# A change to a kernel

A Trainium2 kernel in raw Bass. Each change is traced through the code before it is run; then its result is given, and at the end why.

## The inputs

From the reference program:

~~~python
kernel_name = 'mk_seq_preln_d1_jaxref_r8_9fd931'
~~~

The reference program's inputs, by name, type and shape:

~~~text
L0_attn_x: float32 [16, 256, 128]
L0_attn_W_kv: float32 [128, 32]
L0_attn_g_kv: float32 [32]
L0_attn_W_kdec: float32 [32, 128]
L0_attn_W_vdec: float32 [32, 128]
L0_attn_W_q: float32 [128, 64]
L0_attn_W_qdec: float32 [64, 128]
L0_attn_W_krope: float32 [128, 512]
L0_attn_W_qrope: float32 [64, 512]
L0_attn_W_o: float32 [128, 128]
L0_ffn_phi_w: float32 [2048, 128]
L0_ffn_phi_b: float32 [2048]
L0_ffn_expert_w: float32 [64, 128, 128]
L0_ffn_expert_b: float32 [64, 128]
~~~

## The kernel

This version passes the check below. Parts that the changes do not touch are left out, as marked.

~~~python
import concourse.bass as bass
from concourse import mybir
from contextlib import ExitStack
F32 = mybir.dt.float32
F32R = mybir.dt.float32r
BF16 = mybir.dt.bfloat16
F16 = mybir.dt.float16
ALU = mybir.AluOpType
ACT = mybir.ActivationFunctionType
AX = mybir.AxisListType
BATCH, T, D = 16, 256, 128
HEADS, HD, ROPE = 16, 8, 32
QR, KVR = 64, 32
SCALE = float(HD + ROPE) ** -0.5
GROUPS, PER = 4, 4
EXPERTS, SLOTS = 64, 32
NS = EXPERTS * SLOTS
HALF, HALF_E = NS // 2, EXPERTS // 2
TILES = BATCH * T // 128
LN_EPS, RMS_EPS = 1e-5, 1e-6
CLIP_LOW, CLIP_HIGH = -33000.0, 65000.0
ROWS = 96
# ... lines 23 to 26 left out
def wait(eng, sem, value):
    if isinstance(value, int) and value <= 0:
        return
    eng.wait_ge(sem, value)
class Chain:
    def __init__(self, eng, sem):
        self.eng, self.sem, self.per, self.n, self.base = eng, sem, None, 0, 0
# ... lines 34 to 45 left out
def layer_kernel(nc, x, w_qkv, w_k, w_q, w_kcv, w_qc, g_kv, w_o, phi_t, phi_b, exp_w, exp_b,
                 c_ident, c_rope, c_mask, c_ones, c_same, c_dshift, c_cshift, c_expert,
                 content_d, rope_d, max_d, out):
    with ExitStack() as stack:
        def sb(name, shape, dt=F32):
            return stack.enter_context(nc.sbuf_tensor(name, shape, dt))
        x2 = sb("x2", [128, TILES, D])
# ... lines 53 to 55 left out
        ident = sb("ident", [128, 128])
# ... lines 57 to 59 left out
        md, mdT = sb("md", [128, ROWS]), sb("mdT", [ROWS, 2, 128], F32R)
        den, rden = sb("den_d", [128, HALF_E]), sb("rden_d", [128, 2, HALF_E])
# ... lines 62 to 66 left out
        mcT, yt, shift_c, same, mc = attention_and_dispatch(
            nc, stack, x, w_qkv, w_k, w_q, w_kcv, w_qc, g_kv, w_o, phi_t, phi_b, exp_w, exp_b,
            c_ident, c_rope, c_mask, c_same, c_dshift, c_cshift, c_expert, content_d, rope_d, x2,
            xn2, xT2h, xT2l, ident, raw, high, low, e, md, mdT, den, rden, even)
        combine(nc, x2, even, xT2h, xT2l, ident, raw, high, low, mcT, yt, shift_c, same, mc, out)
def attention_and_dispatch(nc, outer, x, w_qkv, w_k, w_q, w_kcv, w_qc, g_kv, w_o, phi_t, phi_b,
                           exp_w, exp_b, c_ident, c_rope, c_mask, c_same, c_dshift, c_cshift,
                           c_expert, content_d, rope_d, x2, xn2, xT2h, xT2l, ident, raw, high, low,
                           e, md, mdT, den_d, rden_d, even):
    with ExitStack() as stack, ExitStack() as first:
        def sb(name, shape, dt=F32):
            return first.enter_context(nc.sbuf_tensor(name, shape, dt))
        def pb(name, shape, dt=F32):
            return stack.enter_context(nc.psum_tensor(name, shape, dt))
        def sem(name):
            return stack.enter_context(nc.semaphore(name))
        prod = [sb(f"prod{i}", [128, 2, 2, T]) for i in range(2)]
        early = prod[1][:, :, :, :].rearrange("p a b t -> p (a b t)")
        craw = early[:, 0:384].rearrange("p (a c) -> p a c", a=3)
# ... lines 86 to 88 left out
        wqkv = sb("wqkv", [128, QR + KVR])
# ... lines 90 to 93 left out
        rope = sb("rope", [128, 2, T])
        maskf = sb("maskf", [128, 128])
        ident16, identb = sb("ident16", [128, 128], F16), sb("identb", [128, 128], BF16)
        mask = sb("mask", [128, 2, 128], BF16)
        differ, last = sb("differ", [128, 128]), sb("last", [1, 128])
# ... lines 99 to 116 left out
        qs = [sb(f"qs{i}", [128, HEADS, T], F16) for i in range(2)]
        ks = [sb(f"ks{i}", [128, HEADS, T], F16) for i in range(2)]
# ... lines 119 to 121 left out
        vp = [sb(f"vp{i}", [128, 2, 2, 8, 32]) for i in range(2)]
        accs = sb("accs", [128, 2 * T])
        rden, outn, outT = sb("rden", [128, 32]), sb("outn", [128, 2 * D]), sb("outT", [128, T])
        def late(name, shape, dt=F32):
            return outer.enter_context(nc.sbuf_tensor(name, shape, dt))
        first.close()
# ... lines 128 to 132 left out
        def later(name, shape, dt=F32):
            return stack.enter_context(nc.sbuf_tensor(name, shape, dt))
# ... lines 135 to 146 left out
        pre, post = pb("pre", [128, 512]), pb("post", [128, 512])
        content_raw = craw[:, 0, :].rearrange("p (g e c d) -> p e d g c", g=GROUPS, e=2, c=2)
        def content_order(tile):
            return tile[:, :].rearrange("p (e d g c) -> p e d g c", e=2, d=HD, g=GROUPS)
        AHEAD = 13
        def proj_of(n):
            return acc if n < AHEAD and n % 2 else proj
        lat = pre[:, 0:2 * KVR]
        max_at = [post[0:8, 0:128].bitcast(F16), pre[0:8, 0:128].bitcast(F16)]
        latents_cast, latents_ready = sem("latents_cast"), sem("latents_ready")
        first_loaded, loaded, x_first = sem("first_loaded"), sem("weights_loaded"), sem("x_first")
# ... lines 158 to 163 stand in the diff
        def pairs(stack):
            return stack[96:128, :, :].rearrange("p h t -> p (h t)").bitcast(F32)
        c_set, weights_ready = sem("chain_setup"), sem("weights_ready")
        c_ln1, mom1, rstd1_ready, nb1_ready = (sem("chain_ln1"), sem("moments1"), sem("rstd1"),
                                               sem("nb1"))
        c_ln2, mom2, rstd2_ready, nb2_ready = (sem("chain_ln2"), sem("moments2"), sem("rstd2"),
                                               sem("nb2"))
        var_ready, var2_ready, skv_ready = sem("var_ready"), sem("var2_ready"), sem("skv_ready")
        xn_ready, xT_ps, xTh_ready, xTl_ready = (sem("xn_ready"), sem("xT_ps"), sem("xTh_ready"),
                                                 sem("xTl_ready"))
        qh_ready, ql_ready = sem("qh_ready"), sem("ql_ready")
# ... lines 175 to 177 left out
        proj_done, proj_read = sem("proj_done"), sem("proj_read")
# ... lines 179 to 207 left out
        ew_in, d_filled, d_cast, c_in = (sem("ew_in"), sem("d_filled"), sem("d_cast"),
# ... lines 209 to 219 left out
        xs_ready, den_sum, c_ex = sem("xs_ready"), sem("d_chain_den"), sem("d_chain_ex")
        sv_ready, sr_ready = sem("sv_ready"), sem("sr_ready")
        x_ps, sx_ready, th_ready, th_ps, thT_ready, d_y_ps, d_y_ready = (
            sem("x_ps"), sem("sx_ready"), sem("th_ready"), sem("th_ps"), sem("thT_ready"),
            sem("d_y_ps"), sem("d_y_ready"))
        xs = raw
        TILE_STEPS = 2 * TILES + 3
        WITH = [(LAST - 1, 2), (LAST - 1, 6), (LAST - 1, 7)] + [(LAST, s) for s in range(8)]
        def tile_at(k, s):
            return WITH.index((k, s)) if (k, s) in WITH else None
        def made(u, lag):
# ... lines 231 to 237 stand in the diff
                step(k, k % 2, {lead: 0 <= k + lead < BATCH for lead in range(-3, 4)})
        def weighed(s):
            return (-1, s + 2) if s < 6 else (0, s - 6)
        LATE = (6,)
        def unit_heads(u):
            for e in range(2):
                g = 2 * (u % 2) + e
                yield g, e, 8 * (u // 4) + 2 * g + (u // 2) % 2
        CONTENT = 4
        PHI_AT = [(BATCH - 2, 5), (BATCH - 2, 7), (BATCH - 1, 1), (BATCH - 1, 3)]
        def phi_chunk(k, s):
            return PHI_AT.index((k, s)) if (k, s) in PHI_AT else None
        CHUNKS = [(0, 0), (0, 1), (1, 0), (1, 1), None, (0, 2), (0, 3), (1, 2), (1, 3)]
        AT_SLOT = [(1, 5), (1, 6), (1, 7), (1, 8), (2, 0), (2, 1), (2, 2), (2, 3)]
        with nc.Block() as block:
# ... lines 253 to 266 stand in the diff
                    sp.dma_start(wo[64 * half:64 * half + 64, :],
                                 w_o.rearrange("(g e c) n -> e g c n", g=GROUPS, e=2)[half]
                                 ).then_inc(loaded, 16)
                sp.dma_start(x2[:, 4:10, :], x_v[:, 4:10, :]).then_inc(x_rest, 16)
                sp.dma_start(x2[:, 10:, :], x_v[:, 10:, :]).then_inc(x_rest, 16)
                def step(k, par, has):
                    nxt = 1 - par
                    def rope_at(p, side, part):
                        return rope_d[p, side, part].rearrange("p n -> (p n)").rearrange(
                            "(e r g n) -> e r g n", e=2, r=ROPE, g=GROUPS)
                    def send(p, half, side, buf, part, sent):
                        sp.dma_start(rope_at(p, side, part)[half].rearrange("r g n -> g r n"),
                                     buf[:, :]).then_inc(sent, 16)
                    def send_hi(b, p, half, side):
                        wait(sp, rope_hi, 4 * b + 2 * half + side + 1)
                        send(p, half, side, rh[side][half], 0, hi_out[side][half])
                    def send_lo(b, p, half, side):
                        wait(sp, rope_lo, 4 * b + 2 * half + side + 1)
                        send(p, half, side, rl[side][half], 1, lo_out[side][half])
                    def fetch(b, p, half):
                        heads = slice(8 * half, 8 * half + 8)
                        arrived = stack_in[half][p]
                        def rotated(side, part):
                            out_done = (hi_out, lo_out)[part][side][half]
                            wait(sp, out_done, 16 * (b + 1))
                            dst = (ks[p], qs[p])[side]
                            src = rope_at(p, side, part)[half]
                            for r in ((0, 64), (32,), (0, 32), (64,))[2 * side + part]:
                                sp.dma_start(dst[r:r + 32, heads, :].rearrange(
                                                 "p h t -> p (h t)"),
                                             src.rearrange("r g n -> r (g n)")
# ... lines 298 to 301 left out
                        wait(sp, content_out, 32 * (b + 1))
                        for side, dst, parts in ((0, ks[p], (0, 1, 0)), (1, qs[p], (0, 0, 1))):
                            for i, part in enumerate(parts):
                                src = content_d[p, part].rearrange("p n -> (p n)").rearrange(
                                        "(s e d n) -> s e d n", s=2, e=2, d=HD)[1 - side, half]
                                sp.dma_start(dst[96 + 8 * i:104 + 8 * i, heads, :].rearrange(
                                                 "p h t -> p (h t)"),
                                             src).then_inc(arrived, 16)
                        rotated(1, 1)
                    if has[1]:
                        send_lo(k + 1, nxt, 0, 0)
                        send_hi(k + 1, nxt, 0, 1)
                        wait(sp, content_lo, k + 2)
                        for part, buf in ((0, ch), (1, cl)):
                            sp.dma_start(content_d[nxt, part].rearrange("p n -> (p n)").rearrange(
                                             "(s p t) -> p s t", s=2, p=128),
                                         buf[:, :].rearrange("p (s t) -> p s t", s=2)
# ... lines 319 to 326 stand in the diff
                        send_lo(k + 1, nxt, 1, 0)
                    if has[1]:
                        send_hi(k + 1, nxt, 1, 1)
                        send_lo(k + 1, nxt, 1, 1)
                        wait(sp, st_done, 8 * k)
                        fetch(k + 1, nxt, 1)
                    if has[2]:
                        send_hi(k + 2, par, 0, 0)
                    if k == 0:
                        sp.wait_ge(weights_ready, 1)
                        sp.dma_start(raw[:, :], phi_t).then_inc(phi_in, 16)
                        sp.dma_start(bias[:, :], phi_b.unsqueeze(0)).then_inc(phi_in, 16)
                    if k == BATCH:
                        sp.wait_ge(phi_ps, 4)
                        sp.dma_start(raw[0:ROWS, HALF:], c_dshift).then_inc(shift_in, 16)
                steps(step)
                sp.wait_ge(xT2l_ready, BATCH)
                sp.dma_start(same[:, :], c_same).then_inc(c_in, 16)
                sp.dma_start(rawc[:, :], c_cshift).then_inc(c_in, 16)
                sp.dma_start(ew[:, :, :], exp_w.rearrange("n d h -> d n h")).then_inc(ew_in, 16)
                by_place = exp_b.rearrange("(c i) h -> i c h", i=4)
                for i in range(4):
                    sp.dma_start(eb[32 * i:32 * i + 32, :, :], by_place[i].unsqueeze(0)
                                 .broadcast_to([32, NCH, D])).then_inc(eb_in, 16)
                sp.wait_ge(shift_in, 16)
            @block.gpsimd
            def _(pool):
# ... lines 354 to 367 stand in the diff
                        w = e[:, (u - 2) % 4, :].rearrange("p (n s) -> p n s", s=SLOTS)
                        pool.tensor_tensor(w, w, rden_d[:, u % 2, :].unsqueeze(2)
                                           .broadcast_to([128, HALF_E, SLOTS]),
                                           ALU.mult).then_inc(scaled, 1)
                def step(k, par, has):
                    def inverse_root(dst, src, ready, done, turn):
                        wait(pool, ready, turn)
                        pool.tensor_tensor(dst[:, :], src[:, :], power[:, :],
                                           ALU.pow).then_inc(done, 1)
                    def causal(s):
                        lead, u = weighed(s)
# ... lines 379 to 383 left out
                        pool.affine_select(out=diag, in_=diag, compare_op=ALU.is_ge, fill=0.0,
                                           base=0, pattern=[[0, 4], [1, 128]],
                                           channel_multiplier=-1).then_inc(masked, 1)
                    def add(b, side, half):
                        turn = 4 * b + 2 * half + side
                        wait(pool, proj_read, 9 * b + (5 * half + 2 * side + 2))
                        wait(pool, rope_lo, turn - 1)
                        pool.tensor_tensor(rot[side][:, :].rearrange("p (c t) -> p c t", c=2),
                                           prod[side][:, :, 0, :], prod[side][:, :, 1, :],
                                           ALU.add).then_inc(rope_sum, 1)
                    def rest(b, side, half):
                        turn = 4 * b + 2 * half + side
                        wait(pool, rope_hi, turn + 1)
# ... lines 397 to 415 stand in the diff
                            add(k + 1, 0, 1)
                        if s == 4 and has[1]:
                            add(k + 1, 1, 1)
                        if s == 6 and has[2]:
                            add(k + 2, 0, 0)
                        causal(s)
                        if s == 1 and has[1]:
                            wait(pool, content_hi, k + 2)
                            wait(pool, content_out, 32 * (k + 1))
                            pool.tensor_tensor(cl[:, :], cf[:, :], ch[:, :],
# ... lines 426 to 439 left out
                pool.memset(mcm[:, :, SLOTS:], 0.0).then_inc(late_filled, 1)
                pool.memset(power_d[:, :], -0.5).then_inc(late_filled, 1)
                pool.wait_ge(late_filled, 2)
                for u in range(len(WITH), TILE_STEPS):
                    tile(u)
                for half in range(2):
                    pool.wait_ge(sv_ready, half + 1)
                    pool.tensor_tensor(sr[:, half, :], sv[:, half, :], power_d[:, :],
                                       ALU.pow).then_inc(sr_ready, 1)
            @block.scalar
# ... lines 450 to 471 stand in the diff
                    if u == 0:
                        act.wait_ge(shift_in, 16)
                        act.activation(shift, raw[0:ROWS, HALF:], ACT.Copy).then_inc(d_cast, 1)
                    if made(u, 1):
                        b = (u - 1) % 2
                        act.wait_ge(md_ps, u)
                        wait(act, shifted, u - 2)
                        act.activation(mdT[:, b, :], turn_md, ACT.Copy).then_inc(mdT_ready, 1)
                        act.wait_ge(shifted, u)
                        wait(act, summed, u - 4)
# ... lines 482 to 488 left out
                def step(k, par, has):
# ... lines 490 to 505 left out
                    def maxima_out(b, p, half):
# ... lines 507 to 512 left out
                        act.dma_start(qs[p][120:121, 8 * half:8 * half + 8, :],
                                      mT[half][:, :]).then_inc(m_in, 16)
                    def normalise(dst, b, scale, shift, ready, done):
                        wait(act, ready, b + 1)
                        for i in range(2):
                            ins = act.activation(dst(i), x2[:, 2 * b + i, :], ACT.Identity,
                                                 bias=shift[:, i:i + 1], scale=scale[:, i:i + 1])
                        ins.then_inc(done, 1)
                    for s in range(8):
# ... lines 522 to 557 left out
                        if k == -2 and s == 1:
                            prepare()
                        if s == 3 and has[1]:
                            rotary_hi(k + 1, 0, 1)
                        if s == 3 and has[2]:
                            wait(act, lat_ps, k + 3)
                            wait(act, proj_done, 9 * (k + 1))
                            act.activation(lq[par][:, :], pre[:, T:2 * T],
                                           ACT.Copy).then_inc(qh_ready, 1)
                            wait(act, rkv_ready, k + 2)
                            for i in range(2):
# ... lines 569 to 574 stand in the diff
                        if s == 5 and has[2]:
                            wait(act, rkv_ready, k + 3)
                            wait(act, ql_ready, k + 3)
                            wait(act, kvT_ps, k + 2)
                            for i in range(2):
                                ins = act.activation(
                                    kvn[:, i], lat[:, KVR * i:KVR * i + KVR].unsqueeze(1)
# ... lines 582 to 587 stand in the diff
                            wait(act, kvT_ps, k + 3)
# ... lines 589 to 594 stand in the diff
                                           ACT.Copy).then_inc(xT2h_ready, 1)
                        if s == 7 and has[1]:
                            wait(act, v_ps, k + 2)
                            wait(act, pv_done, 4 * k)
                            for c in range(2):
                                ins = act.activation(
                                    vp[1 - par][:, :, c, :, 16 * c:16 * c + 8],
                                    pre[:, T:].rearrange("p (i c h d) -> p i c h d", i=2, c=2,
                                                         h=8)[:, :, c], ACT.Copy)
                            ins.then_inc(v_ready, 1)
                        if s == 7 and has[2]:
# ... lines 606 to 655 left out
            def _(dve):
                def keys_content():
                    setup = Chain(dve, c_set)
                    dve.wait_ge(few_loaded, 16 * 8)
                    for part, order in ((0, "p e d g c"), (1, "p c e g d")):
                        src = craw[:, 1 + part, :].rearrange("p (g e c d) -> " + order, g=GROUPS,
                                                             e=2, c=2)
                        dst = cgain[:, part, :].rearrange(
                            "p (e d g c) -> p e d g c" if part == 0 else "p (c e g d) -> p c e g d",
                            e=2, g=GROUPS, c=2)
                        for c in range(2):
                            at = (slice(None),) * 4 + (c,) if part == 0 else (slice(None), c)
                            ins = dve.tensor_scalar(dst[at], src[at], gain[:, 0:1],
                                                    float(KVR) ** 0.5, ALU.mult, ALU.mult)
                    setup.link(ins)
                    setup.link(dve.tensor_copy(wkcv[:, :, :], cgain[:, :, :]))
                    for r in (32, 96):
                        ins = dve.tensor_tensor(wkcv[r:r + 32, :, :], cgain[r:r + 32, :, :],
                                                wkcv[r:r + 32, :, :].bitcast(F32), ALU.subtract)
                    ins.then_inc(weights_ready, 1)
                    dve.wait_ge(weights_ready, 1)
                def rotary_weights():
                    dve.wait_ge(wk_cast, 1)
                    dve.tensor_tensor(wkl, raw[:, 0:1024], wkh.bitcast(F32),
                                      ALU.subtract).then_inc(wk_ready, 1)
                    dve.wait_ge(wq_cast, 1)
                    dve.tensor_tensor(wql, raw[:, 1024:], wqh.bitcast(F32),
# ... lines 683 to 696 stand in the diff
                        if made(u, 2):
                            dve.wait_ge(den_sum, u - 1)
                            wait(dve, scaled, u - 3)
                            dve.reciprocal(rden_d[:, u % 2, :], den_d[:, :]).then_inc(e_sums, 1)
                    if made(u, 0):
                        lg = logits_of(u)
                        dve.wait_ge(lg_done, u + 1)
                        wait(dve, md_ps, u)
                        dve.tensor_reduce(md[:, 0:HALF_E],
                                          lg.rearrange("p (n s) -> p n s", s=SLOTS), AX.X,
                                          ALU.max).then_inc(md_ready, 1)
# ... lines 708 to 754 left out
                def step(k, par, has):
# ... lines 756 to 768 left out
                    def rotate(s):
# ... lines 770 to 776 left out
                        dve.tensor_tensor(prod[side][:, c % 2],
                                          proj_of(9 * b + m).rearrange("p (a t) -> p a t", a=2),
                                          rope[:, :, :], ALU.mult).then_inc(proj_read, 1)
                    def stats_of(b, stats, chain):
                        for i in range(2):
                            ins = dve.bn_stats(stats[:, i, :], x2[:, 2 * b + i, :])
# ... lines 783 to 793 left out
                        dve.scalar_tensor_tensor(nb[:, :], moments[:, :, 0], -1.0, rstd[:, :],
                                                 ALU.mult, ALU.mult).then_inc(done, 1)
                    for s in range(8):
                        if s != 0 and has[0]:
                            maxima(s)
                        if s == 4 and has[2]:
                            wait(dve, qh_ready, k + 3)
                            wait(dve, ssum_ready, k + 3)
                            dve.tensor_tensor(lq[par][64:128, :], pre[64:128, T:2 * T],
                                              lq[par][64:128, :].bitcast(F32),
                                              ALU.subtract).then_inc(ql_ready, 1)
# ... lines 805 to 812 stand in the diff
                            wait(dve, o_ps, k - 1)
                            heads = post[:, :].rearrange("p (h a) -> p h a", a=16)
                            dve.reciprocal(rden[:, :], heads[:, :, HD:HD + 1].rearrange(
                                "p h a -> p (h a)")).then_inc(den_ready, 1)
                            wait(dve, oT_ps, k - 2)
                            wait(dve, den_ready, k - 1)
                            dve.tensor_tensor(outn[:, :].rearrange("p (h d) -> p h d", d=HD),
                                              heads[:, :, 0:HD], rden[:, :].unsqueeze(2)
                                              .broadcast_to([128, 32, HD]),
                                              ALU.mult).then_inc(outn_ready, 1)
                        if s == 0 and has[0]:
                            maxima(s)
                        if s == 3 and has[-2]:
                            moments_of(k - 2, stats2, c_ln2, moments2, mom2, var2, var2_ready)
                        rotate(s)
                        if s == 1 and has[2]:
                            wait(dve, xTh_ready, k + 3)
                            dve.tensor_tensor(xTl[:, :], pre[:, 0:T], xTh[:, :].bitcast(F32),
# ... lines 831 to 836 stand in the diff
                            dve.tensor_tensor(x2[:, at, :], post[:, T:].rearrange(
                                                  "p (i d) -> p i d", i=2), x2[:, at, :],
                                              ALU.add).then_inc(x2_ready, 1)
# ... lines 840 to 847 stand in the diff
                            moments_of(k + 3, stats, c_ln1, moments, mom1, var, var_ready)
                        if s == 6 and has[2]:
                            wait(dve, kvh_ready, k + 3)
                            dve.tensor_tensor(lkv[par][64:128, :], pre[64:128, 0:T],
                                              lkv[par][64:128, :].bitcast(F32),
                                              ALU.subtract).then_inc(kvl_ready, 1)
                        if s == slot(k, 6) and has[-2]:
                            wait(dve, xT2h_ready, k - 1)
                            at = slice(T * (k - 2), T * (k - 1))
                            dve.tensor_tensor(xT2l[:, at], post[:, 0:T], xT2h[:, at].bitcast(F32),
                                              ALU.subtract).then_inc(xT2l_ready, 1)
# ... lines 859 to 869 left out
                    if k == -3:
                        dve.wait_ge(latents_cast, 1)
                        dve.tensor_tensor(wll[:, 0:QR], wqkv[:, 0:QR], wlh[:, 0:QR].bitcast(F32),
                                          ALU.subtract)
                        dve.tensor_tensor(wll[:, QR:], wqkv[:, :], wlh[:, QR:].bitcast(F32),
# ... lines 875 to 886 left out
                def add0(c):
                    dve.wait_ge(exp0_done, c + 1)
                    wait(dve, added0, c - 1)
                    first = even[0][:, 0, :] if c == 1 else raw[:, 0:512]
                    dve.tensor_tensor(raw[:, 0:512], first, even[c // 4][:, c % 4, :],
# ... lines 892 to 902 left out
            def _(pe):
                def slots(half):
                    pe.wait_ge(xs_ready, half + 1)
                    pe.wait_ge(e_done, 2 * TILES - 1 + half)
                    for i in range(8):
                        c = 8 * half + i
                        ins = pe.transpose(logits_of(half)[:, 128 * i:128 * i + 128],
                                           xs[:, 128 * c:128 * c + 128], ident[:, :])
                    ins.then_inc(x_ps, 1)
                def tile(u):
                    t, rnd = u % TILES, u // TILES
                    if made(u, 1):
                        if u == 1:
                            pe.wait_ge(mT_ready, 2 * BATCH)
                            pe.wait_ge(d_filled, 1)
                        pe.wait_ge(md_ready, u)
                        wait(pe, mdT_ready, u - 1)
                        pe.transpose(turn_md, md[:, :], ident[:, :]).then_inc(md_ps, 1)
# ... lines 921 to 964 left out
                    if u > TILES and made(u, 1):
# ... lines 966 to 970 left out
                        pe.transpose(turn_mc, mcm[:, v % 2, :], ident[:, :]).then_inc(mc_ps, 1)
                def step(k, par, has):
                    def project(b, p, m):
# ... lines 974 to 985 left out
                        else:
                            side, c = CHUNKS[m]
                            parts = []
                            for a in range(2):
                                w = slice(256 * c + 128 * a, 256 * c + 128 * a + 128)
                                if side == 0:
                                    parts.append(((wkh[:, w], xTh[:, :]), (wkh[:, w], xTl[:, :]),
                                                  (wkl[:, w], xTh[:, :])))
                                else:
                                    parts.append(((wqh[:, w], q), (wql[:, w], q)))
                        for a, passes in enumerate(parts):
                            for i, (w, moving) in enumerate(passes):
# ... lines 998 to 1000 left out
                    def keys_by_queries(s):
# ... lines 1002 to 1008 left out
                        for g, e, h in unit_heads(u):
                            for i, j in ((0, 0), (0, 1), (1, 1)):
                                at = 128 * PLACES[e][i, j]
                                ins = pe.matmul(score[:, e, at:at + 128],
                                                ks[p][:, h, 128 * i:128 * i + 128],
                                                qs[p][:, h, 128 * j:128 * j + 128],
                                                start=True, stop=True)
                        ins.then_inc(st_done, 1)
                    def queries_by_keys(s):
# ... lines 1018 to 1020 left out
                        for g, e, h in unit_heads(s):
# ... lines 1022 to 1025 left out
                            for i, j, at in ((0, 0, 0), (1, 1, 128), (1, 0, 256)):
                                ins = pe.matmul(bank[:, at:at + 128],
                                                qs[par][0:120, h, 128 * i:128 * i + 128],
                                                ks[par][0:120, h, 128 * j:128 * j + 128],
                                                start=False, stop=True, skip_group_check=True)
                        ins.then_inc(rows_done, 1)
                    def weigh(quarter):
                        half, c = quarter // 2, quarter % 2
                        wait(pe, masked, 8 * (k - 1) + 2 * quarter + 2)
                        for i, q in ((0, 0), (0, 1), (1, 1)):
                            for g in range(GROUPS):
                                at = 128 * PLACES[g % 2][i, q]
                                to = T * half + 128 * q
                                ins = pe.matmul(acc[32 * g:32 * g + 32, to:to + 128],
                                                vp[1 - par][:, i, c, 4 * half + g, :],
# ... lines 1041 to 1045 left out
                    def turn_maxima(b, half):
                        if half:
                            wait(pe, v_ready, k + 1 if has[0] else BATCH)
                        elif has[-2]:
# ... lines 1050 to 1056 left out
                    def turn_two(dst, src, done):
                        for i in range(2):
                            ins = pe.transpose(dst[:, 128 * i:128 * i + 128], src(i), ident[:, :])
# ... lines 1060 to 1068 left out
                    for s in range(8):
# ... lines 1070 to 1078 left out
                        if s == 0 and has[1]:
                            if k == -1:
                                pe.wait_ge(zeroed, 14)
# ... lines 1082 to 1121 left out
                        if s == 2 and has[2]:
# ... lines 1123 to 1127 left out
                            for n, (w, moving) in enumerate(passes):
# ... lines 1129 to 1131 left out
                            for i in range(2):
                                for n, (w, rows) in enumerate(passes):
# ... lines 1134 to 1146 left out
                        if s == 7 and has[-1]:
# ... lines 1148 to 1151 left out
                            for i in range(2):
                                for half in range(2):
                                    at = T * half + 128 * i
                                    to = T * i + 128 * half
                                    ins = pe.transpose(post[:, to:to + 128], accs[:, at:at + 128],
                                                       ident[:, :])
                            ins.then_inc(o_ps, 1)
                        j = phi_chunk(k, s)
                        if j is not None:
                            pe.wait_ge(phi_in, 32)
                            pe.wait_ge(proj_read, 9 * BATCH)
                            wait(pe, low_ready, j)
                            at = slice(512 * j, 512 * j + 512)
# ... lines 1165 to 1171 stand in the diff
                pe.wait_ge(ew_in, 16)
                def turn(g):
                    pe.wait_ge(th_ready, g + 1)
                    wait(pe, thT_ready, g - 1)
                    for i in range(4):
                        ins = pe.transpose(turned_bank(g)[:, 128 * i:128 * i + 128],
                                           th[:, 4 * g + i, :], ident[:, :])
                    ins.then_inc(th_ps, 1)
                def expert(g):
                    pe.wait_ge(thT_ready, g + 1)
                    wait(pe, d_y_ready, g - 1)
# ... lines 1183 to 1191 left out
                def logits0(c):
                    if c >= 12:
                        pe.wait_ge(exp0_done, c - 3)
                    elif c >= 10:
# ... lines 1196 to 1227 left out
def combine(nc, x2, even, xT2h, xT2l, ident, raw, phT_h, phT_l, mcT, yt, shift, same, mc, out):
    with ExitStack() as stack:
        def sb(name, shape, dt=F32):
            return stack.enter_context(nc.sbuf_tensor(name, shape, dt))
        def pb(name, shape, dt=F32):
            return stack.enter_context(nc.psum_tensor(name, shape, dt))
        def sem(name):
            return stack.enter_context(nc.semaphore(name))
# ... lines 1236 to 1263 left out
        def place(q, j):
# ... lines 1265 to 1269 left out
        with nc.Block() as block:
            @block.sync
            def _(sp):
                def step(q, par, make, use, end):
                    if end:
                        sp.wait_ge(res_ready, q - 1)
                        sp.dma_start(out_v[:, 4 * (q - 2):4 * (q - 1), :],
                                     res[:, par]).then_inc(stored[par], 16)
                steps(step)
                for i in range(2):
                    sp.wait_ge(stored[i], 16 * STEPS // 2)
            @block.scalar
            def _(act):
                def step(q, par, make, use, end):
# ... lines 1284 to 1287 left out
                    def rounded(j):
                        act.wait_ge(scaled, 4 * (q - 1) + place(q, j))
# ... lines 1290 to 1303 left out
            def _(dve):
                def step(q, par, make, use, end):
                    def gather(j):
                        dve.wait_ge(exp_done, NCH * (q - 1) + 4 * j + 4)
                        if j == 1:
                            wait(dve, sum_ready, q - 1)
                            first = e[par][0]
                        else:
                            dve.wait_ge(added, 4 * (q - 1) + j - 1)
                            first = acc[:, :, :]
                        dve.tensor_tensor(acc[:, :, :], first, e[par][j],
# ... lines 1315 to 1345 left out
                    if end:
                        dve.wait_ge(t_ps, q - 1)
                        wait(dve, stored[par], 16 * (q // 2 - 1))
                        dve.tensor_tensor(res[:, par], tps[:, :]
                                          .rearrange("p (i d) -> p i d", i=4),
                                          x2[:, 4 * (q - 2):4 * (q - 1), :],
# ... lines 1352 to 1374 left out
            def _(pe):
                def step(q, par, make, use, end):
# ... lines 1377 to 1393 left out
                    def weigh(j):
                        first, two = 4 * j, 4 * j
                        if split(q) and j >= 2:
# ... lines 1397 to 1400 left out
                            for c in range(first, two):
# ... lines 1402 to 1408 left out
                        else:
                            pe.wait_ge(scaled, 4 * (q - 1) + place(q, j))
                        if j == 0:
                            wait(pe, yT_ready, q - 1)
                        for c in range(two, first + 4):
# ... lines 1414 to 1425 left out
                    if end:
# ... lines 1427 to 1429 left out
                        for i in range(4):
                            ins = pe.transpose(tps[:, 128 * i:128 * i + 128],
                                               yT[:, 128 * i:128 * i + 128], ident[:, :])
# ... lines 1433 to 1443 left out
def kernel(**inputs):
# ... lines 1445 to 1456 left out
    rope = np.stack([np.cos(angle).T, np.sin(angle).T * sign[:, None]], 1)
    rope = np.tile(rope, (GROUPS, 1, 1)).astype(np.float32)
# ... lines 1459 to 1468 left out
    arrays = {
        "x": a["L0_attn_x"],
        "w_qkv": np.concatenate([a["L0_attn_W_q"], a["L0_attn_W_kv"]], axis=1),
        "w_k": rotary_columns(a["L0_attn_W_krope"]),
        "w_q": rotary_columns(a["L0_attn_W_qrope"]),
        "w_kcv": np.stack([a["L0_attn_W_kdec"], a["L0_attn_W_vdec"]], axis=1),
# ... lines 1475 to 1481 left out
        "c_ident": np.eye(128, dtype=np.float32),
        "c_rope": rope, "c_mask": mask, "c_ones": ones, "c_same": same, "c_dshift": dshift,
# ... lines 1484 to 1489 left out
    content_d = nc.dram_tensor("content_d", (2, 2, 128, 2 * T), F16, kind="Internal").ap()
# ... lines 1491 to 1496 left out
~~~

## The check

Each version is built for the chip and then run in the instruction-level simulator with its race detector on. The run must end, and the outputs must be finite and agree with the reference within bounds. A version can fail by a data race, a semaphore race, a deadlock, NaN or inf, wrong values, a read of memory that it has not written, or a refusal by the build. The simulator fills memory that was never written with NaN and refuses most reads of bytes that still belong to an earlier tile.

## Change 1, to the kernel above

~~~diff
--- before.py
+++ after.py
@@ -158,6 +158,8 @@
         x_rest, few_loaded = sem("x_rest"), sem("few_loaded")
         zeroed, filled, cast = sem("zeroed"), sem("stacks_filled"), sem("weights_cast")
         filled_late = sem("late_stacks_filled")
+        rope_in = sem("rope_in")
+        wqkv_in, x_second = sem("wqkv_in"), sem("x_second")
         wk_in, wk_cast, wk_ready = sem("wk_in"), sem("wk_cast"), sem("wk_ready")
         wq_in, wq_cast, wq_ready = sem("wq_in"), sem("wq_cast"), sem("wq_ready")
         MINUS_ONES = -0.007857322692871094
@@ -231,7 +233,7 @@
             return 0 <= u - lag < 2 * TILES
         def slot(k, s):
             return s + 1 if (k, s) >= WITH[1] else s
-        LOADS = 6
+        LOADS = 5
         STACKED = 16 * 12
         def steps(step):
             for k in range(FIRST, LAST + 1):
@@ -253,14 +255,17 @@
             @block.sync
             def _(sp):
                 x_v = x.rearrange("b (i p) d -> p (b i) d", p=128)
-                sp.dma_start(x2[:, 0:4, :], x_v[:, 0:4, :]).then_inc(x_first, 16)
-                for dst, src in ((wqkv[:, :], w_qkv), (ident[:, :], c_ident)):
-                    sp.dma_start(dst, src).then_inc(first_loaded, 16)
+                sp.dma_start(x2[:, 0:2, :], x_v[:, 0:2, :]).then_inc(x_first, 16)
+                sp.dma_start(wqkv[:, :], w_qkv).then_inc(wqkv_in, 16)
+                sp.dma_start(ident[:, :], c_ident).then_inc(first_loaded, 16)
                 sp.dma_start(raw[:, 0:1024], w_k).then_inc(wk_in, 16)
                 for i in range(2):
                     sp.dma_start(raw[64 * i:64 * i + 64, 1024:], w_q).then_inc(wq_in, 16)
-                for dst, src in ((rope[:, :, :], c_rope), (maskf[:, :], c_mask)):
-                    sp.dma_start(dst, src).then_inc(loaded, 16)
+                for i in range(4):
+                    sp.dma_start(craw[32 * i:32 * i + 32, 1:3, :], w_kcv).then_inc(few_loaded, 16)
+                sp.dma_start(x2[:, 2:4, :], x_v[:, 2:4, :]).then_inc(x_second, 16)
+                sp.dma_start(rope[:, :, :], c_rope).then_inc(rope_in, 16)
+                sp.dma_start(maskf[:, :], c_mask).then_inc(loaded, 16)
                 for i in range(2):
                     sp.dma_start(craw[64 * i:64 * i + 64, 0, :], w_qc).then_inc(loaded, 16)
                 for half in range(2):
@@ -319,8 +324,8 @@
                                          ).then_inc(content_out, 16)
                         send_lo(k + 1, nxt, 0, 1)
                         if k == -1:
-                            sp.wait_ge(filled, 2)
-                            sp.wait_ge(filled_late, 2)
+                            sp.wait_ge(filled, 1)
+                            sp.wait_ge(filled_late, 3)
                         wait(sp, st_done, 8 * (k - 1) + 4)
                         fetch(k + 1, nxt, 0)
                         send_hi(k + 1, nxt, 1, 0)
@@ -354,14 +359,13 @@
                 fills = [(power[:, :], -0.5), (vp[0][:, :, 0], 0.0), (vp[0][:, :, 1], 0.0), (vp[1][:, :, 0], 0.0),
                          (vp[1][:, :, 1], 0.0), (differ[:, 127:], 0.0), (last[:, 0:127], 0.0),
                          (last[:, 127:], 1.0), (xn2[:, :, D:], 1.0)]
-                for p in range(2):
-                    for c in range(2):
-                        fills.append((vp[p][:, :, c, :, 16 * c + 8:16 * c + 16], 1.0))
-                for n, (place, value) in enumerate(fills):
-                    pool.memset(place, value).then_inc(zeroed, 1)
-                    pool.wait_ge(zeroed, n + 1)
-                pool.memset(md[:, HALF_E:], 0.0).then_inc(d_filled, 1)
-                pool.wait_ge(d_filled, 1)
+                one = [(vp[p][:, :, c, :, 16 * c + 8:16 * c + 16], 1.0)
+                       for p in range(2) for c in range(2)]
+                def fill(places, first):
+                    for n, (place, value) in enumerate(places):
+                        pool.memset(place, value).then_inc(zeroed, 1)
+                        pool.wait_ge(zeroed, first + n + 1)
+                fill(fills[0:5], 0)
                 def tile(u):
                     if made(u, 2):
                         pool.wait_ge(e_sums, u - 1)
@@ -397,19 +401,24 @@
                         wait(pool, lo_out[side][half], 16 * b)
                         pool.tensor_tensor(rl[side][half][:, :], rot[side][:, :], rh[side][half][:, :],
                                            ALU.subtract).then_inc(rope_lo, 1)
-                    if k == -2:
-                        pool.wait_ge(cast, 3)
-                        pool.memset(differ[0:1, 0:127], -1.0).then_inc(zeroed, 1)
-                        pool.memset(pairs(ks[1]), MINUS_ONES).then_inc(filled_late, 1)
-                        pool.memset(pairs(qs[1]), 0.0).then_inc(filled_late, 1)
-                        pool.wait_ge(filled_late, 2)
                     for s in range(8):
                         if s == 3 and has[-2]:
                             inverse_root(rstd2, var2, var2_ready, rstd2_ready, k - 1)
                         if s == 4 and has[2]:
                             inverse_root(rkv, skv, skv_ready, rkv_ready, k + 3)
+                        if s == 4 and k == -2:
+                            pool.wait_ge(cast, 3)
+                            fill([(differ[0:1, 0:127], -1.0)] + one, 9)
                         if s == 6 and has[3]:
                             inverse_root(rstd, var, var_ready, rstd1_ready, k + 4)
+                        if s == 6 and k == -3:
+                            fill(fills[5:], 5)
+                            pool.memset(md[:, HALF_E:], 0.0).then_inc(d_filled, 1)
+                            pool.wait_ge(d_filled, 1)
+                            pool.memset(pairs(ks[1]), MINUS_ONES).then_inc(filled_late, 1)
+                            pool.memset(pairs(qs[1]), 0.0).then_inc(filled_late, 1)
+                            pool.memset(pairs(qs[0]), 0.0).then_inc(filled_late, 1)
+                            pool.wait_ge(filled_late, 3)
                         if s == 0 and has[1]:
                             add(k + 1, 1, 0)
                         if s == 2 and has[1]:
@@ -450,22 +459,24 @@
             def _(act):
                 for i in range(4):
                     act.dma_start(gain[32 * i:32 * i + 32, :], g_kv).then_inc(few_loaded, 16)
-                for i in range(4):
-                    act.dma_start(craw[32 * i:32 * i + 32, 1:3, :], w_kcv).then_inc(few_loaded, 16)
-                act.wait_ge(first_loaded, 32)
+                act.wait_ge(wqkv_in, 16)
                 act.activation(wlh[:, 0:QR], wqkv[:, 0:QR], ACT.Copy)
                 act.activation(wlh[:, QR:], wqkv[:, :], ACT.Copy).then_inc(latents_cast, 1)
                 def prepare():
                     act.wait_ge(wq_in, 32)
                     act.activation(wqh, raw[:, 1024:], ACT.Copy).then_inc(wq_cast, 1)
+                def casts():
+                    act.wait_ge(first_loaded, 16)
                     act.activation(ident16[:, :], ident[:, :], ACT.Copy).then_inc(cast, 1)
                     act.activation(identb[:, :], ident[:, :], ACT.Copy).then_inc(cast, 1)
                     act.wait_ge(zeroed, 6)
                     act.activation(differ[:, 0:127], ident[:, 1:128], ACT.Copy).then_inc(cast, 1)
+                def queries_content():
                     act.wait_ge(loaded, 16 * LOADS)
                     for c in range(2):
                         act.activation(content_order(wqch)[:, :, :, :, c],
                                        content_raw[:, :, :, :, c], ACT.Copy).then_inc(cast, 1)
+                def masks():
                     for i in range(2):
                         act.activation(mask[:, i, :], maskf[:, :], ACT.Copy).then_inc(cast, 1)
                 def tile(u):
@@ -569,6 +580,8 @@
                                 ins = act.activation(sq[:, i], lat[:, KVR * i:KVR * i + KVR],
                                                      ACT.Square, accum_out=ssum[:, i:i + 1])
                             ins.then_inc(ssum_ready, 1)
+                        if s == 3 and k == -2:
+                            casts()
                         if s == slot(k, 4) and has[-2]:
                             normalise(lambda i: xn2[:, 2 * (k - 2) + i, 0:D], k - 2, rstd2, nb2,
                                       nb2_ready, xn2_ready)
@@ -582,6 +595,8 @@
                                     .broadcast_to([128, 4, KVR]), ACT.Copy,
                                     scale=rkv[:, i:i + 1])
                             ins.then_inc(kvn_ready, 1)
+                        if s == 5 and k == -2:
+                            queries_content()
                         if s == 5 and has[1]:
                             rotary_hi(k + 1, 1, 1)
                         if s == 6 and has[2]:
@@ -589,6 +604,8 @@
                             wait(act, v_ps, k + 1)
                             act.activation(lkv[par][:, :], pre[:, 0:T],
                                            ACT.Copy).then_inc(kvh_ready, 1)
+                        if s == 6 and k == -2:
+                            masks()
                         if s == slot(k, 6) and has[-2]:
                             wait(act, xT2_ps, k - 1)
                             act.activation(xT2h[:, T * (k - 2):T * (k - 1)], post[:, 0:T],
@@ -683,14 +700,13 @@
                                       ALU.subtract).then_inc(wq_ready, 1)
                 def queries_content():
                     dve.wait_ge(loaded, 16 * LOADS)
-                    dve.wait_ge(cast, 7)
+                    dve.wait_ge(cast, 5)
                     for c in range(2):
                         dve.tensor_tensor(content_order(wqcl)[:, :, :, :, c],
                                           content_raw[:, :, :, :, c],
                                           content_order(wqch)[:, :, :, :, c].bitcast(F32),
                                           ALU.subtract)
                 dve.memset(pairs(ks[0]), MINUS_ONES).then_inc(filled, 1)
-                dve.memset(pairs(qs[0]), 0.0).then_inc(filled, 1)
                 def tile(u):
                     t, rnd = u % TILES, u // TILES
                     def reciprocal():
@@ -805,8 +821,8 @@
                             dve.tensor_scalar(skv[:, :], ssum[:, :], float(KVR * RMS_EPS), None,
                                               ALU.add).then_inc(skv_ready, 1)
                         if s == 5 and k == -2:
+                            keys_content()
                             queries_content()
-                            keys_content()
                         if s == 4 and has[-2]:
                             shift_of(nb2, moments2, rstd2, rstd2_ready, k - 1, nb2_ready)
                         if s == 0 and has[-2]:
@@ -831,6 +847,7 @@
                                               ALU.subtract).then_inc(xTl_ready, 1)
                         if k == -2 and s == 1:
                             rotary_weights()
+                            dve.wait_ge(rope_in, 16)
                         if s == 2 and has[-2]:
                             wait(dve, y_ps, k - 1)
                             at = slice(2 * (k - 2), 2 * (k - 1))
@@ -840,8 +857,10 @@
                             wait(dve, x2_ready, k - 1)
                             stats_of(k - 2, stats2, c_ln2)
                         if s == 5 and has[3]:
-                            if k + 3 < 2:
+                            if k == -3:
                                 dve.wait_ge(x_first, 16)
+                            elif k == -2:
+                                dve.wait_ge(x_second, 16)
                             else:
                                 dve.wait_ge(x_rest, 32)
                             stats_of(k + 3, stats, c_ln1)
@@ -1165,7 +1184,7 @@
                             pe.matmul(proj[:, :], differ[:, :], raw[:, at], start=True, stop=False)
                             pe.matmul(proj[:, :], last[:, :], bias[:, at], start=False,
                                       stop=True).then_inc(phi_ps, 1)
-                pe.wait_ge(first_loaded, 32)
+                pe.wait_ge(first_loaded, 16)
                 steps(step)
                 for u in range(len(WITH), TILE_STEPS):
                     tile(u)
~~~

### Trace

1. Hunks in order.
 - Semaphores `rope_in`, `wqkv_in`, `x_second` are added.
 - `LOADS` goes 6→5.
 - SP loads: `x_first` covers x2 tiles 0:2 and `x_second` tiles 2:4. `wqkv` counts on `wqkv_in`, `ident` on `first_loaded`, rope on `rope_in`. The four `w_kcv` loads move here from ACT.
 - SP at k=-1 waits `filled` 1 and `filled_late` 3.
 - Pool start: only `fills[0:5]` are done there.
 - Pool steps: the rest of the fills, `md`, and the pair fills with `qs[0]` go at k=-3 s=6. The `differ` row and vp ones go at k=-2 s=4.
 - ACT: `prepare` is split into `casts` (s=3), `queries_content` (s=5) and `masks` (s=6), all at k=-2.
 - DVE: `cast` 7→5, the `qs[0]` memset is dropped, `keys_content` runs before `queries_content`, a `rope_in` wait comes at k=-2 s=1, and there are separate x waits.
 - PE: `first_loaded` 32→16.

2. DMA counts. `loaded` gets maskf 1, w_qc 2, wo 2 = 5 increments of 16, and the waits ask 16*5 = 80. `few_loaded` gets 4 gain loads from ACT and 4 w_kcv loads from SP = 128; `dve.wait_ge(few_loaded, 16 * 8)` asks the full 128, so two issuing queues sharing it do no harm. `first_loaded` has one DMA, and both printed waits ask 16. `wqkv_in`, `rope_in` and `x_second` each have one DMA and a wait of 16. No partial count is used. The Trainium skill's DMA page says only the full increment proves that the data landed; every one of these waits asks that.

3. x2 readers. At k=-3, DVE `stats_of(0)` reads tiles 0,1 after `x_first`. At k=-2, `stats_of(1)` reads tiles 2,3 after `x_second`. At k=-1, batch 2 reads tiles 4,5 after `x_rest` 32. ACT `normalise` reads x2 after its `ready` semaphore, which descends from those statistics. All three batches are covered.

4. wqkv. ACT waits `wqkv_in` before both casts; DVE subtracts at k=-3 after `latents_cast` 1. ACT reads ident only in `casts`, behind `act.wait_ge(first_loaded, 16)`, and PE waits the same before `steps`. Closed for the printed readers.

5. `zeroed` by hand. At start: 1..5 (power, four vp zero halves). At k=-3 s=6, `fill(fills[5:], 5)`: n=0..3 waits 6..9. At k=-2 s=4, `fill([...] + one, 9)`: five places, waits 10..14. PE's `pe.wait_ge(zeroed, 14)` at k=-1 now covers every fill. `act.wait_ge(zeroed, 6)` means `differ[:, 127:]` is done. Only Pool increments, and it waits after each, so no value is ambiguous. The vp ones still follow the vp zeros.

6. Does the differ row race with ACT's copy into `differ[:, 0:127]`? `pool.wait_ge(cast, 3)` stands right before it, and `cast` 3 is that copy. No.

7. Is there a cycle among the moved waits? Pool at k=-2 s=4 first does `inverse_root(rkv...)`, needing `skv_ready` 1, from DVE, from ACT's `ssum_ready` at s=3, issued before `casts`. Then `cast` 3 needs ident and `zeroed` 6, which Pool did at k=-3. ACT at s=5 needs `rkv_ready` 1 (before Pool's cast wait) and `ql_ready` 1, which DVE gives at s=4. ACT then runs `queries_content`, needing only DMAs. DVE at s=5 waits `cast` 5 = 3 casts + 2. ACT needs nothing from DVE after its s=4 in the printed lines. ACT lines 522 to 557 are left out. No printed cycle.

8. `craw` lies in `prod[1]`. ACT's reads of `craw[:, 0]` moved from s=1 to s=5; can DVE's rotation overwrite them? DVE's side 1 products write `prod[1]`. DVE's own `queries_content` reads the same bytes at k=-2 s=5, so the side 1 rotation of batch 0 must come later in its stream; the same block waits `cast` 5, the end of ACT's reads. `rotate(s)` follows the s=5 block. Pool's `add(0, 1, 0)` comes at k=-1 s=0, which fits. Closed by `dve.wait_ge(cast, 5)`.

9. `weights_ready` is now incremented before wqcl is written. Can PE read wqcl early? It feeds the content chunk, m=4, whose lines are left out. For n=4, `proj_of` gives `proj`, last used by n=2. Reusing that bank needs the DVE read of n=2, `proj_read` at least 3. Chunk 2 is (1,0), whose rotation writes `prod[1]` and by step 8 follows `queries_content` on DVE. VectorE's queue is strict FIFO, so the bank reuse should carry the order, though the PE wait itself is unseen. wqch is ordered through the same DVE wait. Values for wkcv come from `keys_content`, still ending in `weights_ready`.

10. SP reuses raw at k=0 after `weights_ready`. The raw readers are `rotary_weights` and ACT's casts, ordered before `keys_content` by `wk_cast`/`wq_cast` and DVE order. Unaffected.

11. `mask` leaves the chain that `cast` 7 gave. ACT writes it at k=-2 s=6, after its own `loaded` wait. The score rows run for a batch present at k=0; ACT's k=-1 activations gate PE before that. Its exact reader is in omitted lines; the margin is a whole step. identb and ident16 precede `cast` 5.

12. rope. DVE waits `rope_in` at k=-2 s=1. Batch 0's first rotation needs wk_ready, incremented immediately before that wait in `rotary_weights`. Its DVE read therefore comes later. Closed.

13. Pair fills. Pool fills ks[1], qs[1], qs[0], partitions 96:128, all fp32 SBUF views, legal for Pool; DVE fills ks[0]. `filled` 1 and `filled_late` 3 match. SP's first fetch waits both. ACT's maxima DMA to qs[p][120:121] follows `rkv_ready` 1, which Pool issues after `pool.wait_ge(filled_late, 3)`. Dropping the cast wait in front of the pair fills concerned `differ`; no printed alias puts live data in ks/qs then.

14. `md[:, HALF_E:]` is filled before `d_filled` 1, and DVE writes the other columns. Three more semaphores exist; the total cannot be formed from the printed lines.

15. Every changed count balances. The riskiest access is PE's read of wqcl after the swapped order, closed through DVE's FIFO and the reuse of `proj`. The ACT read of craw is closed by `dve.wait_ge(cast, 5)`. The residual risk lies in omitted waits. The forecast is that the version should pass.

Verdict before the run: it passes the check (chance of passing: 86 in 100).

### Result

The version passed the check. It also gave the right result on a Trainium2 chip.

## Why change 1 passed

A near version failed with a data race:

~~~text
RaceCondition: Single-core race (core 0)
READ(rope) without proper synchronization with prior op WRITE(rope) that updates weights_loaded to 16, but this READ only waited on weights_loaded >= 0. The prior op is SDMA packets on HWDGE queue of SP (qSPDynamicHW) engines 0,1,2,3,4,5,6,7,8,9,10,11,12,13,14,15 (#11 on engine 0).
Prior Instruction I-63 :  SP DMACopy out=[dt.float32@rope_set:[[512, 128], [1, 512]]] in=[dt.float32@in_c_rope_set:[[512, 128], [1, 512]]] queue=qSPDynamicHW mode=Copy oob_is_err=True cce_op=AluOpType.bypass single_packet=False ant_dge_precooked=True  update:S[weights_loaded]+=16
[cut]
~~~

From that version to this one:

~~~diff
--- before.py
+++ after.py
@@ -159,4 +159,5 @@
         zeroed, filled, cast = sem("zeroed"), sem("stacks_filled"), sem("weights_cast")
         filled_late = sem("late_stacks_filled")
+        rope_in = sem("rope_in")
         wqkv_in, x_second = sem("wqkv_in"), sem("x_second")
         wk_in, wk_cast, wk_ready = sem("wk_in"), sem("wk_cast"), sem("wk_ready")
@@ -233,5 +234,5 @@
         def slot(k, s):
             return s + 1 if (k, s) >= WITH[1] else s
-        LOADS = 6
+        LOADS = 5
         STACKED = 16 * 12
         def steps(step):
@@ -264,6 +265,6 @@
                     sp.dma_start(craw[32 * i:32 * i + 32, 1:3, :], w_kcv).then_inc(few_loaded, 16)
                 sp.dma_start(x2[:, 2:4, :], x_v[:, 2:4, :]).then_inc(x_second, 16)
-                for dst, src in ((rope[:, :, :], c_rope), (maskf[:, :], c_mask)):
-                    sp.dma_start(dst, src).then_inc(loaded, 16)
+                sp.dma_start(rope[:, :, :], c_rope).then_inc(rope_in, 16)
+                sp.dma_start(maskf[:, :], c_mask).then_inc(loaded, 16)
                 for i in range(2):
                     sp.dma_start(craw[64 * i:64 * i + 64, 0, :], w_qc).then_inc(loaded, 16)
@@ -847,4 +848,5 @@
                         if k == -2 and s == 1:
                             rotary_weights()
+                            dve.wait_ge(rope_in, 16)
                         if s == 2 and has[-2]:
                             wait(dve, y_ps, k - 1)
~~~

The easiest break is the first rotary product, where DVE reads `rope[:, :, :]` in `rotate`. In the near version rope's DMA still counted on `loaded`. The printed waits on that semaphore were only the two in the `queries_content` functions, at k=-2, s=5. The message shows a READ(rope) that "only waited on weights_loaded >= 0" against SP's DMACopy, so a rotation ran ahead of those waits.

Here the DMA increments `rope_in` by 16, and DVE executes `dve.wait_ge(rope_in, 16)` right after `rotary_weights()`. Batch 0's key chunks use `wkl`, written in that function, so no rotation can precede the wait in DVE's stream. `LOADS = 5` matches the five DMAs left on `loaded`: maskf, two w_qc, two wo.

In the starting kernel, ACT waited for all six loads inside `prepare` at k=-2, s=1, before its s=3 increment of `qh_ready`, which DVE awaits at s=4. That chain likely covered the first rotation. Moving the wait to s=5 removed it.

The rule, from the message and the DMA page: a reader must be ordered after the completion of the DMA that fills its bytes, and a wait for that DMA's full completion count gives this order.

The trace in hindsight. The forecast was right. Step 12 decided it: the rope read lies behind `dve.wait_ge(rope_in, 16)`. One detail there is false: "incremented immediately before that wait". After `wk_ready`, `rotary_weights` still waits for `wq_cast` and writes `wql`, which increments `wq_ready`; the argument survives. The trace did not see that the moved ACT `loaded` wait had been likely cover for rope. Recounted and right: `loaded` 80, `few_loaded` 128, `zeroed` 5, 9, 14. Steps 8, 9 and 11 rested on left-out lines: the rotation slots, PE's wait before the content chunk, the reader of `mask`. Step 15 called the wqcl read riskiest. The pass settles that no race showed there in this run, and the chip gave the right result.

To carry over. When a wait covering several loads moves later in one engine's stream, list every buffer those loads fill and find, for each reader on every engine, the wait that now precedes its first read.
